# Causal attention: mask for the row-max pass moved from a TensorE matmul to a fused VectorE add-and-reduce

A Trainium2 kernel in raw Bass, reviewed for correctness before it was run.

## The reference

~~~python
import numpy as np
import jax
import jax.numpy as jnp
def _softmax(x, axis=-1):
    return jax.nn.softmax(x, axis=axis)
def _gelu(x):
    return jax.nn.gelu(x, approximate=True)
def _silu(x):
    return jax.nn.silu(x)
def _sigmoid(x):
    return jax.nn.sigmoid(x)
def _layernorm(x, axis=-1, eps=1e-05):
    m = jnp.mean(x, axis=axis, keepdims=True)
    v = jnp.var(x, axis=axis, keepdims=True)
    return (x - m) / jnp.sqrt(v + eps)
def _scatter_add(tgt, idx, src, axis=0):
    return tgt.at[idx].add(src)
def _segment_sum(src, seg, n):
    return jax.ops.segment_sum(src, seg, n)
kernel_name = 'mk_seq_preln_d1_jaxref_r4_b820ba'
def setup_inputs(seed: int=0):
    np.random.seed(seed)
    _w = jnp.asarray
    def _L0_attn_setup():
        import jax, jax.numpy as jnp
        import numpy as np
        B, T, D, H = (4, 512, 256, 16)
        HD = D // H
        NEG = -np.finfo(np.float32).max
        key = jax.random.key(seed)
        ks = jax.random.split(key, 9)
        s = 1.0 / np.sqrt(D)
        return {'x': jax.random.normal(ks[0], (B, T, D), jnp.float32), 'wq': jax.random.normal(ks[1], (D, D), jnp.float32) * s, 'bq': jax.random.normal(ks[2], (D,), jnp.float32) * 0.02, 'wk': jax.random.normal(ks[3], (D, D), jnp.float32) * s, 'bk': jax.random.normal(ks[4], (D,), jnp.float32) * 0.02, 'wv': jax.random.normal(ks[5], (D, D), jnp.float32) * s, 'bv': jax.random.normal(ks[6], (D,), jnp.float32) * 0.02, 'wo': jax.random.normal(ks[7], (D, D), jnp.float32) * s, 'bo': jax.random.normal(ks[8], (D,), jnp.float32) * 0.02}
    _L0_attn_in = _L0_attn_setup()
    def _L0_ffn_setup():
        import jax, jax.numpy as jnp
        import numpy as np
        DIM = 256
        DEPTH = 2
        HEADS = 8
        DIM_HEAD = 64
        WINDOW = 128
        INNER = HEADS * DIM_HEAD
        HID = int(DIM * 4 * 2 / 3)
        B, N = (2, 2048)
        QK_SCALE = 8.0
        def shift_token(t):
            t1, t2 = jnp.split(t, 2, axis=-1)
            t2 = jnp.pad(t2, ((0, 0), (1, 0), (0, 0)))[:, :-1]
            return jnp.concatenate([t1, t2], axis=-1)
        def l2norm(t):
            return t / jnp.clip(jnp.linalg.norm(t, axis=-1, keepdims=True), 1e-12)
        def rotate_half(x):
            x1, x2 = jnp.split(x, 2, axis=-1)
            return jnp.concatenate([-x2, x1], axis=-1)
        def rotary_xpos(q, k):
            n = q.shape[-2]
            half_idx = jnp.arange(0, DIM_HEAD, 2, dtype=jnp.float32)
            inv_freq = 1.0 / 10000.0 ** (half_idx / DIM_HEAD)
            t = jnp.arange(n, dtype=jnp.float32)
            freqs = t[:, None] * inv_freq[None, :]
            freqs = jnp.concatenate([freqs, freqs], axis=-1)
            base = (half_idx + 0.4 * DIM_HEAD) / (1.4 * DIM_HEAD)
            power = (t - n // 2) / float(WINDOW // 2)
            scale = base[None, :] ** power[:, None]
            scale = jnp.concatenate([scale, scale], axis=-1)
            cos, sin = (jnp.cos(freqs), jnp.sin(freqs))
            q = q * cos * scale + rotate_half(q) * sin * scale
            k = k * cos / scale + rotate_half(k) * sin / scale
            return (q, k)
        def local_attention(q, k, v):
            b, h, n, d = q.shape
            w = n // WINDOW
            bq = q.reshape(b, h, w, WINDOW, d) * QK_SCALE
            bk = k.reshape(b, h, w, WINDOW, d)
            bv = v.reshape(b, h, w, WINDOW, d)
            def look_around(t):
                p = jnp.pad(t, ((0, 0), (0, 0), (1, 0), (0, 0), (0, 0)))
                return jnp.concatenate([p[:, :, :w], p[:, :, 1:]], axis=3)
            bk, bv = (look_around(bk), look_around(bv))
            bt = jnp.arange(n).reshape(w, WINDOW)
            btp = jnp.pad(bt, ((1, 0), (0, 0)), constant_values=-1)
            btk = jnp.concatenate([btp[:w], btp[1:]], axis=1)
            sim = jnp.einsum('bhwid,bhwjd->bhwij', bq, bk)
            i = bt[:, :, None]
            j = btk[:, None, :]
            mask = (i < j) | (i > j + WINDOW) | (j == -1)
            sim = jnp.where(mask, -jnp.finfo(sim.dtype).max, sim)
            attn = jax.nn.softmax(sim, axis=-1)
            out = jnp.einsum('bhwij,bhwjd->bhwid', attn, bv)
            return out.reshape(b, h, n, d)
        def _layer(x, wqkv, qs, ksc, wo, lg, lb, w1, b1, w2, b2):
            b, n, _ = x.shape
            h = shift_token(x)
            qkv = h @ wqkv
            q, k, v = jnp.split(qkv, 3, axis=-1)
            to_heads = lambda t: t.reshape(b, n, HEADS, DIM_HEAD).transpose(0, 2, 1, 3)
            q, k, v = (to_heads(q), to_heads(k), to_heads(v))
            q = l2norm(q) * qs
            k = l2norm(k) * ksc
            q, k = rotary_xpos(q, k)
            o = local_attention(q, k, v)
            o = o.transpose(0, 2, 1, 3).reshape(b, n, INNER)
            x = x + o @ wo
            h = shift_token(x)
            mu = h.mean(-1, keepdims=True)
            var = h.var(-1, keepdims=True)
            h = (h - mu) / jnp.sqrt(var + 1e-05) * lg + lb
            h = h @ w1 + b1
            a, g = jnp.split(h, 2, axis=-1)
            h = a * jax.nn.gelu(g, approximate=False)
            x = x + h @ w2 + b2
            return x
        key = jax.random.key(seed)
        ks = jax.random.split(key, 6)
        return {'x': jax.random.normal(ks[0], (B, N, DIM), jnp.float32), 'wqkv': jax.random.normal(ks[1], (DEPTH, DIM, 3 * INNER), jnp.float32) * 0.02, 'q_scale': jnp.ones((DEPTH, DIM_HEAD), jnp.float32), 'k_scale': jnp.ones((DEPTH, DIM_HEAD), jnp.float32), 'wo': jax.random.normal(ks[2], (DEPTH, INNER, DIM), jnp.float32) * 0.02, 'ln_g': jnp.ones((DEPTH, DIM), jnp.float32), 'ln_b': jnp.zeros((DEPTH, DIM), jnp.float32), 'w1': jax.random.normal(ks[3], (DEPTH, DIM, 2 * HID), jnp.float32) * 0.02, 'b1': jnp.zeros((DEPTH, 2 * HID), jnp.float32), 'w2': jax.random.normal(ks[4], (DEPTH, HID, DIM), jnp.float32) * 0.02, 'b2': jnp.zeros((DEPTH, DIM), jnp.float32)}
    _L0_ffn_in = _L0_ffn_setup()
    _d = {'L0_attn_x': _L0_attn_in['x'], 'L0_attn_wq': _L0_attn_in['wq'], 'L0_attn_bq': _L0_attn_in['bq'], 'L0_attn_wk': _L0_attn_in['wk'], 'L0_attn_bk': _L0_attn_in['bk'], 'L0_attn_wv': _L0_attn_in['wv'], 'L0_attn_bv': _L0_attn_in['bv'], 'L0_attn_wo': _L0_attn_in['wo'], 'L0_attn_bo': _L0_attn_in['bo'], 'L0_ffn_wqkv': _L0_ffn_in['wqkv'], 'L0_ffn_q_scale': _L0_ffn_in['q_scale'], 'L0_ffn_k_scale': _L0_ffn_in['k_scale'], 'L0_ffn_wo': _L0_ffn_in['wo'], 'L0_ffn_ln_g': _L0_ffn_in['ln_g'], 'L0_ffn_ln_b': _L0_ffn_in['ln_b'], 'L0_ffn_w1': _L0_ffn_in['w1'], 'L0_ffn_b1': _L0_ffn_in['b1'], 'L0_ffn_w2': _L0_ffn_in['w2'], 'L0_ffn_b2': _L0_ffn_in['b2']}
    _x0 = _d['L0_attn_x']
    _d['L0_attn_x'] = jax.random.normal(jax.random.fold_in(jax.random.key(seed), 1), (4, 1024, 256), dtype=_x0.dtype)
    del _x0
    return _d
def reference(L0_attn_x, L0_attn_wq, L0_attn_bq, L0_attn_wk, L0_attn_bk, L0_attn_wv, L0_attn_bv, L0_attn_wo, L0_attn_bo, L0_ffn_wqkv, L0_ffn_q_scale, L0_ffn_k_scale, L0_ffn_wo, L0_ffn_ln_g, L0_ffn_ln_b, L0_ffn_w1, L0_ffn_b1, L0_ffn_w2, L0_ffn_b2):
    def _L0_attn_ref(x, wq, bq, wk, bk, wv, bv, wo, bo):
        import jax, jax.numpy as jnp
        import numpy as np
        B, T, D, H = (4, 512, 256, 16)
        HD = D // H
        NEG = -np.finfo(np.float32).max
        b, t, d = x.shape
        def proj(w, bias):
            y = x @ w + bias
            return y.reshape(b, t, H, HD).transpose(0, 2, 1, 3)
        q = proj(wq, bq)
        k = proj(wk, bk)
        v = proj(wv, bv)
        scale = 1.0 / np.sqrt(HD).astype(np.float32)
        scores = jnp.einsum('bhqd,bhkd->bhqk', q, k) * scale
        mask = jnp.triu(jnp.full((t, t), NEG, jnp.float32), k=1)
        attn = jax.nn.softmax(scores + mask, axis=-1)
        out = jnp.einsum('bhqk,bhkd->bhqd', attn, v)
        out = out.transpose(0, 2, 1, 3).reshape(b, t, d)
        return out @ wo + bo
    def _L0_ffn_ref(x, wqkv, q_scale, k_scale, wo, ln_g, ln_b, w1, b1, w2, b2):
        import jax, jax.numpy as jnp
        import numpy as np
        DIM = 256
        DEPTH = 2
        HEADS = 8
        DIM_HEAD = 64
        WINDOW = 128
        INNER = HEADS * DIM_HEAD
        HID = int(DIM * 4 * 2 / 3)
        B, N = (2, 2048)
        QK_SCALE = 8.0
        def shift_token(t):
            t1, t2 = jnp.split(t, 2, axis=-1)
            t2 = jnp.pad(t2, ((0, 0), (1, 0), (0, 0)))[:, :-1]
            return jnp.concatenate([t1, t2], axis=-1)
        def l2norm(t):
            return t / jnp.clip(jnp.linalg.norm(t, axis=-1, keepdims=True), 1e-12)
        def rotate_half(x):
            x1, x2 = jnp.split(x, 2, axis=-1)
            return jnp.concatenate([-x2, x1], axis=-1)
        def rotary_xpos(q, k):
            n = q.shape[-2]
            half_idx = jnp.arange(0, DIM_HEAD, 2, dtype=jnp.float32)
            inv_freq = 1.0 / 10000.0 ** (half_idx / DIM_HEAD)
            t = jnp.arange(n, dtype=jnp.float32)
            freqs = t[:, None] * inv_freq[None, :]
            freqs = jnp.concatenate([freqs, freqs], axis=-1)
            base = (half_idx + 0.4 * DIM_HEAD) / (1.4 * DIM_HEAD)
            power = (t - n // 2) / float(WINDOW // 2)
            scale = base[None, :] ** power[:, None]
            scale = jnp.concatenate([scale, scale], axis=-1)
            cos, sin = (jnp.cos(freqs), jnp.sin(freqs))
            q = q * cos * scale + rotate_half(q) * sin * scale
            k = k * cos / scale + rotate_half(k) * sin / scale
            return (q, k)
        def local_attention(q, k, v):
            b, h, n, d = q.shape
            w = n // WINDOW
            bq = q.reshape(b, h, w, WINDOW, d) * QK_SCALE
            bk = k.reshape(b, h, w, WINDOW, d)
            bv = v.reshape(b, h, w, WINDOW, d)
            def look_around(t):
                p = jnp.pad(t, ((0, 0), (0, 0), (1, 0), (0, 0), (0, 0)))
                return jnp.concatenate([p[:, :, :w], p[:, :, 1:]], axis=3)
            bk, bv = (look_around(bk), look_around(bv))
            bt = jnp.arange(n).reshape(w, WINDOW)
            btp = jnp.pad(bt, ((1, 0), (0, 0)), constant_values=-1)
            btk = jnp.concatenate([btp[:w], btp[1:]], axis=1)
            sim = jnp.einsum('bhwid,bhwjd->bhwij', bq, bk)
            i = bt[:, :, None]
            j = btk[:, None, :]
            mask = (i < j) | (i > j + WINDOW) | (j == -1)
            sim = jnp.where(mask, -jnp.finfo(sim.dtype).max, sim)
            attn = jax.nn.softmax(sim, axis=-1)
            out = jnp.einsum('bhwij,bhwjd->bhwid', attn, bv)
            return out.reshape(b, h, n, d)
        def _layer(x, wqkv, qs, ksc, wo, lg, lb, w1, b1, w2, b2):
            b, n, _ = x.shape
            h = shift_token(x)
            qkv = h @ wqkv
            q, k, v = jnp.split(qkv, 3, axis=-1)
            to_heads = lambda t: t.reshape(b, n, HEADS, DIM_HEAD).transpose(0, 2, 1, 3)
            q, k, v = (to_heads(q), to_heads(k), to_heads(v))
            q = l2norm(q) * qs
            k = l2norm(k) * ksc
            q, k = rotary_xpos(q, k)
            o = local_attention(q, k, v)
            o = o.transpose(0, 2, 1, 3).reshape(b, n, INNER)
            x = x + o @ wo
            h = shift_token(x)
            mu = h.mean(-1, keepdims=True)
            var = h.var(-1, keepdims=True)
            h = (h - mu) / jnp.sqrt(var + 1e-05) * lg + lb
            h = h @ w1 + b1
            a, g = jnp.split(h, 2, axis=-1)
            h = a * jax.nn.gelu(g, approximate=False)
            x = x + h @ w2 + b2
            return x
        for l in range(DEPTH):
            x = _layer(x, wqkv[l], q_scale[l], k_scale[l], wo[l], ln_g[l], ln_b[l], w1[l], b1[l], w2[l], b2[l])
        return x
    x = L0_attn_x
    x = x + _L0_attn_ref(_layernorm(x, axis=-1), L0_attn_wq, L0_attn_bq, L0_attn_wk, L0_attn_bk, L0_attn_wv, L0_attn_bv, L0_attn_wo, L0_attn_bo)
    x = x + _L0_ffn_ref(_layernorm(x, axis=-1), L0_ffn_wqkv, L0_ffn_q_scale, L0_ffn_k_scale, L0_ffn_wo, L0_ffn_ln_g, L0_ffn_ln_b, L0_ffn_w1, L0_ffn_b1, L0_ffn_w2, L0_ffn_b2)
    return x
_drawn_inputs = setup_inputs
def setup_inputs(seed=0):
    import zlib
    import numpy as np
    out = dict(_drawn_inputs(seed))
    spreads = {'L0_ffn_q_scale': (1.0, 0.6),
     'L0_ffn_k_scale': (1.0, 0.6),
     'L0_ffn_ln_g': (1.0, 0.6),
     'L0_ffn_ln_b': (0.0, 0.8),
     'L0_ffn_b1': (0.0, 0.8),
     'L0_ffn_b2': (0.0, 0.1)}
    factors = {'L0_attn_bq': 8.0,
     'L0_attn_bk': 8.0,
     'L0_attn_bv': 2.699,
     'L0_attn_bo': 2.947,
     'L0_ffn_wqkv': 3.035,
     'L0_ffn_wo': 2.948}
    for name, (base, spread) in spreads.items():
        noise = np.random.default_rng([zlib.crc32(name.encode()), seed]).standard_normal(out[name].shape)
        drawn = base * np.exp(spread * noise) if base else spread * noise
        out[name] = jnp.asarray(drawn.astype(out[name].dtype))
    for name, factor in factors.items():
        out[name] = (out[name] * factor).astype(out[name].dtype)
    return out
~~~

## The kernel before

This version passed the check below.

Parts that the change does not touch are left out, as marked.

~~~python
import concourse.bass as bass
import numpy as np
from concourse import mybir
from contextlib import ExitStack
F32 = mybir.dt.float32
F32R = mybir.dt.float32r
BF16 = mybir.dt.bfloat16
ALU = mybir.AluOpType
ACT = mybir.ActivationFunctionType
AX = mybir.AxisListType
P = 128
B, T, D = 4, 1024, 256
KD = D // P
NT = T // P
CH = 512
NC = T // CH
TC = CH // P
H1, HD1 = 16, 16
HG = 4
NG = H1 // HG
GF = HG * HD1
VW = 32
TERMS = ((0, 0), (0, 1), (0, 2), (1, 0), (1, 1), (2, 0))
STK = len(TERMS) * HD1
DEPTH, H2, HD2, WIN = 2, 8, 64, 128
INNER = H2 * HD2
HID = int(D * 4 * 2 / 3)
QK_SCALE = 8.0
HT = -(-HID // P)
HL = HID - (HT - 1) * P
GL = P // 2
UT = 2 * HT - 1
DOWN0 = KD * UT * P
WCOLS = DOWN0 + HT * D
EPS = 1e-5
BIG = 3.0e38
# ... lines 37 to 40 left out
class Count:
    def __init__(self, sem, per, credit=0):
        self.sem, self.per, self.credit = sem, per, credit
    def of(self, iteration, item):
        return iteration * self.per + (item + 1 + self.credit)
def wait_apart(eng, passed, sem, value):
    eng.wait_ge(sem, value)
    eng.sem_inc(passed, 1)
def prepare(nc, x_all, ident, neg_half, passed, a):
    with ExitStack() as ctx:
        sb = lambda name, shape, dt=F32: ctx.enter_context(nc.sbuf_tensor(name, shape, dt))
        ps = lambda name, shape: ctx.enter_context(nc.psum_tensor(name, shape, F32))
        sem = lambda name: ctx.enter_context(nc.semaphore(name))
# ... lines 54 to 86 left out
        NI = NC * 2 * KD
# ... lines 88 to 140 left out
        def _(dve):
# ... lines 142 to 148 left out
            def statistics(b, tiles):
                dve.wait_ge(x_in, b * 16 + 16)
                for t in tiles:
                    dve.bn_stats(stats[:, t, :], x_all[:, bass.ds(b * NT + t, 1), :]).then_inc(counted.sem, 1)
            def averages(b):
                wait_apart(dve, passed, counted.sem, counted.of(b, NT - 1))
                for t in range(NT):
                    dve.bn_aggr(mean_var[:, t, :], stats[:, t, :]).then_inc(averaged.sem, 1)
            def take_over(b):
# ... lines 158 to 161 left out
                dve.tensor_copy(rstd[:, :], rstd_next[:, :]).then_inc(moved.sem, 1)
                wait_apart(dve, passed, moved.sem, moved.of(b, 1))
            def normalise(b, t):
                dve.wait_ge(turned_ready.sem, turned_ready.of(b, t - 2))
                dve.tensor_scalar(xn[:, t % 2, :], x_all[:, bass.ds(b * NT + t, 1), :], mean[:, t:t + 1],
                                  rstd[:, t:t + 1], ALU.subtract, ALU.mult).then_inc(xn_ready.sem, 1)
            def copy_v(b, t):
                dve.wait_ge(v_ready.sem, v_ready.of(b, t))
                dve.wait_ge(v_stored[t % 2], b * (16 * NT // 2) + 16 * (t // 2 + 1))
                dve.tensor_tensor(v_out[:, t % 2, :, 0:HD1], v_ps[t % 2][:, 0:D].rearrange("p (h d) -> p h d", h=H1),
                                  b_v[:, :].rearrange("p (h d) -> p h d", h=H1), ALU.add).then_inc(v_copied.sem, 1)
            def high(b, i):
                dve.wait_ge(full_ready.sem, full_ready.of(b, i))
# ... lines 175 to 215 left out
        def _(pool):
            pool.sem_inc(rest_ready.sem, rest_ready.credit)
            def deviations(b):
                pool.wait_ge(averaged.sem, averaged.of(b, NT - 1))
                wait_apart(pool, passed, moved.sem, moved.of(b, -1))
                pool.tensor_scalar(var_eps[:, :], mean_var[:, :, 1], EPS, None, ALU.add).then_inc(var_ready.sem, 1)
                pool.wait_ge(var_ready.sem, var_ready.of(b, 0))
                pool.tensor_tensor(rstd_next[:, :], var_eps[:, :], neg_half[:, 0:NT], ALU.pow).then_inc(rstd_ready.sem, 1)
# ... lines 224 to 236 left out
        def _(act):
# ... lines 238 to 245 left out
            def copy_qk(b, i):
# ... lines 247 to 249 left out
                act.activation(full[:, i % 4, :], qk_ps[i % 2][:, :], ACT.Identity, bias=b_qk[:, m:m + 1],
                               scale=HD1 ** -0.5 if m < KD else 1.0).then_inc(full_ready.sem, 1)
            def batch(b, more):
                for i in range(NI):
# ... lines 254 to 260 left out
            for b in range(B - 1):
                batch(b, True)
            batch(B - 1, False)
        @block.tensor
        def _(pe):
# ... lines 266 to 268 left out
            def turn(b, t):
                pe.wait_ge(xn_ready.sem, xn_ready.of(b, t))
                pe.wait_ge(xn_t_ready.sem, xn_t_ready.of(b, t - 2))
                for k in range(KD):
                    mm = pe.transpose(turned[t % 2][:, k * P:(k + 1) * P], xn[:, t % 2, k * P:(k + 1) * P], ident[:, :])
                mm.then_inc(turned_ready.sem, 1)
            def project_v(b, t):
# ... lines 276 to 301 left out
            for b in range(B - 1):
                batch(b, True)
            batch(B - 1, False)
SETS = [(c, kt) for c in range(NC) for kt in range((c + 1) * TC)]
NS = len(SETS)
DIAGONAL = [n for n, (c, kt) in enumerate(SETS) if kt >= c * TC]
def first_query(c, kt):
    return max(0, kt - c * TC) * P
PIECES = [(qt, k0, min(CH, (qt + 1) * P - k0)) for qt in range(NT) for k0 in range(0, (qt + 1) * P, CH)]
NP = len(PIECES)
SHIFT = 2
SLOTS = 4
SPLIT_SLOT = 1
HALF = HG // 2
SR = SHIFT * HALF * NT
def beside():
    columns = [CH - first_query(*SETS[n]) for n in range(NS) for h in range(HG)]
    pieces, shift, taken, upto, i = [], {}, 0, 0, 0
    for at, cols in enumerate(columns):
        upto += cols * 1.08
        first = i
        while i < NP * HG and taken < upto:
            taken += PIECES[i % NP][2]
            i += 1
            if i == NP * HALF:
                shift[at + 3] = 0
            if i == NP * HG:
                shift[min(at + 3, NS * HG - 1)] = 1
        pieces.append(i - first)
    return pieces, shift
PIECES_AT, SHIFT_AT = beside()
def causal_attention(nc, x_all, ident, ident_b, causal_b, passed, a):
    with ExitStack() as ctx:
        sb = lambda name, shape, dt=F32: ctx.enter_context(nc.sbuf_tensor(name, shape, dt))
        ps = lambda name: ctx.enter_context(nc.psum_tensor(name, [P, CH], F32))
        sem = lambda name: ctx.enter_context(nc.semaphore(name))
        q_stack = sb("q_stack", [P, SLOTS, HG, T], BF16)
        k_stack = sb("k_stack", [P, SLOTS, HG, T], BF16)
        v_sb = sb("v_sb", [P, SLOTS, NT, HG * VW])
        probs = sb("probs", [P, 3, HG, CH])
        piece_negmax = sb("piece_negmax", [P, HG, NP])
        negmax = sb("negmax", [P, HG, NT])
        negmax_parts = sb("negmax_parts", [P, 2, SHIFT, HALF, NT], BF16)
        shift_sb = sb("shift_sb", [SR, 2, P], BF16)
        o_sb = sb("o_sb", [P, NC, CH])
        inv_sum = sb("inv_sum", [P, NC, TC, HG])
        att = sb("att", [P, NC, TC, HG, HD1])
        w_raw = sb("w_raw", [P, WCOLS])
        w_high = sb("w_high", [P, WCOLS])
        b_o = sb("b_o", [P, D])
        bias_in, biased = sem("bias_in"), sem("biased")
        w_zeroed, w_in, w_stored = sem("w_zeroed"), sem("w_in"), sem("w_stored")
        PIECE = WCOLS // 4
        w_high_done = Count(sem("w_high_done"), 4)
        w_low_done = Count(sem("w_low_done"), 4)
        st_ps = [ps(f"st_ps{i}") for i in range(3)]
        s_ps = [ps(f"s_ps{i}") for i in range(3)]
        o_ps, ot_ps = ps("o_ps"), ps("ot_ps")
        shift_ps = ot_ps
        def count(name, items, credit=0):
            return Count(sem(name), SLOTS * items, credit)
        st_ready = count("st_ready", NS * HG)
        exp_done = count("exp_done", NS * HG, 8)
        masked = count("masked", len(DIAGONAL))
        pv_done = count("pv_done", NS, 3)
        s_ready = count("s_ready", NP * HG)
        piece_done = count("piece_done", NP * HG, 3)
        joined = count("joined", 2 * 2)
        parts_done = count("parts_done", 2 * 2)
        shift_ready = count("shift_ready", 2, 2)
        shift_copied = count("shift_copied", 2)
        shift_in = [sem(f"shift_in{i}") for i in range(2)]
# ... lines 374 to 380 left out
        LOAD = 16 * (2 * len(TERMS) + 1)
        block = ctx.enter_context(nc.Block())
        def groups(eng, group, first):
# ... lines 384 to 389 left out
            for s in range(1, SLOTS):
                group((B - 1, s), (B - 1, s - 1), (B - 1, s + 1) if s + 1 < SLOTS else None)
        def shift_there(eng, group, half):
            eng.wait_ge(shift_in[half], (group[0] * SLOTS + group[1]) * (16 * SHIFT) + 16 * SHIFT)
# ... lines 394 to 398 left out
        def _(sp):
            for c in range(NC):
                sp.sem_inc(att_stored[c], 16)
            def load(g):
                slot = g % SLOTS
                if g >= SLOTS:
                    sp.wait_ge(pv_done.sem, when(pv_done, (g // SLOTS - 1, slot), NS, NS - 1))
                for r, (qp, kp) in enumerate(TERMS):
                    for stack, which, part in ((q_stack, 0, qp), (k_stack, 1, kp)):
                        sp.dma_start(stack[r * HD1:(r + 1) * HD1, slot, :, :],
                                     a["qk_scratch"][which, g, part].rearrange("(h d) t -> d h t", d=HD1))\
                            .then_inc(stack_in[slot], 16)
                sp.dma_start(v_sb[:, slot], a["v_scratch"][g]).then_inc(stack_in[slot], 16)
            def store(g, c):
                sp.wait_ge(att_ready.sem, when(att_ready, (g // SLOTS, g % SLOTS), NC, c))
                sp.dma_start(a["att_scratch"][g, c * CH:(c + 1) * CH, :].rearrange("(t p) n -> p t n", p=P),
                             att[:, c].rearrange("p t h d -> p t (h d)")).then_inc(att_stored[c], 16)
            def spread_shift(g, half):
                sp.wait_ge(shift_copied.sem, when(shift_copied, (g // SLOTS, g % SLOTS), 2, half))
                for part in range(SHIFT):
                    sp.dma_start(q_stack[STK + part:STK + part + 1, g % SLOTS, half * HALF:(half + 1) * HALF, :],
                                 shift_sb[part * HALF * NT:(part + 1) * HALF * NT, half, :]).then_inc(shift_in[half], 16)
            def load_ffn_weights(l):
# ... lines 422 to 443 left out
            spread_shift(0, 1)
            store_ffn_weights(0)
            for g in range(B * NG):
                if g >= 1:
                    store(g - 1, 1)
                    if g - 1 + SLOTS < B * NG:
                        load(g - 1 + SLOTS)
                if g + 1 < B * NG:
                    spread_shift(g + 1, 0)
                if g == SPLIT_SLOT + (B - 1) * SLOTS - 2:
                    sp.wait_ge(w_stored, 32)
                    load_ffn_weights(1)
                if g == SPLIT_SLOT + (B - 1) * SLOTS:
                    store_ffn_weights(1)
                store(g, 0)
                if g + 1 < B * NG:
                    spread_shift(g + 1, 1)
            store(B * NG - 1, 1)
            sp.wait_ge(w_stored, 32 * DEPTH)
            for c in range(NC):
                sp.wait_ge(att_stored[c], 16 * (B * NG + 1))
        @block.tensor
        def _(pe):
            for c in (pv_done, shift_ready):
                pe.sem_inc(c.sem, c.credit)
            def loaded(group):
                pe.wait_ge(stack_in[group[1]], group[0] * LOAD + LOAD)
            def score_piece(group, i):
                slot, h, (qt, k0, kw) = group[1], i // NP, PIECES[i % NP]
                pe.wait_ge(piece_done.sem, when(piece_done, group, NP * HG, i - 3))
                last = k0 + kw == (qt + 1) * P
                mm = pe.matmul(s_ps[i % 3][:, 0:kw], q_stack[0:STK, slot, h, qt * P:(qt + 1) * P],
                               k_stack[0:STK, slot, h, k0:k0 + kw], start=True, stop=not last)
                if last:
                    mm = pe.matmul(s_ps[i % 3][:, kw - P:kw], ident_b[:, :], causal_b[:, :], start=False, stop=True)
                mm.then_inc(s_ready.sem, 1)
            def shift_rows(group, half):
                pe.wait_ge(parts_done.sem, when(parts_done, group, 2 * 2, 2 * half + 1))
                pe.matmul(shift_ps[0:SR, 0:P], negmax_parts[:, half].rearrange("p s h t -> p (s h t)"), ident_b[:, :],
                          start=True, stop=True).then_inc(shift_ready.sem, 1)
            def shifted_score(group, i):
                slot, n, h = group[1], i // HG, i % HG
                c, kt = SETS[n]
                q0 = first_query(c, kt)
                if n == 0 and h % HALF == 0:
                    shift_there(pe, group, h // HALF)
                pe.wait_ge(exp_done.sem, when(exp_done, group, NS * HG, i - 3))
                pe.matmul(st_ps[i % 3][:, q0:CH], k_stack[0:STK + SHIFT, slot, h, kt * P:(kt + 1) * P],
                          q_stack[0:STK + SHIFT, slot, h, c * CH + q0:(c + 1) * CH],
                          start=True, stop=True).then_inc(st_ready.sem, 1)
            def add_values(group, n):
                r, slot = group
                c, kt = SETS[n]
                q0 = first_query(c, kt)
                pe.wait_ge(exp_done.sem, when(exp_done, group, NS * HG, n * HG + HG - 1))
                if n in DIAGONAL:
                    pe.wait_ge(masked.sem, when(masked, group, len(DIAGONAL), DIAGONAL.index(n)))
                if kt == 0:
                    pe.wait_ge(o_copied.sem, when(o_copied, group, NC, c - 1))
                for h in range(HG):
                    mm = pe.matmul(o_ps[h * VW:(h + 1) * VW, q0:CH], v_sb[:, slot, kt, h * VW:(h + 1) * VW],
                                   probs[:, n % 3, h, q0:CH], start=kt == 0, stop=kt == (c + 1) * TC - 1,
                                   tile_position=(0, h * VW))
                mm.then_inc(pv_done.sem, 1)
            def turn_output(group, c):
                pe.wait_ge(o_copied.sem, when(o_copied, group, NC, c))
                for j in range(TC):
                    mm = pe.transpose(ot_ps[:, j * P:(j + 1) * P], o_sb[:, c, j * P:(j + 1) * P], ident[:, :])
                mm.then_inc(ot_ready.sem, 1)
            def first(group):
                loaded(group)
                for i in range(NP * HG):
                    score_piece(group, i)
                shift_rows(group, 0)
# ... lines 518 to 520 left out
            def group_work(group, previous, following):
# ... lines 522 to 524 left out
                for i in range(NS * HG):
# ... lines 526 to 534 left out
                    if i % HG == HG - 1:
# ... lines 536 to 542 left out
                        if n == 7:
                            if following:
                                pe.wait_ge(shift_copied.sem, when(shift_copied, following, 2, 0))
                            else:
                                pe.wait_ge(att_ready.sem, when(att_ready, group, NC, -1))
                            turn_output(group, 0)
                if not following:
                    add_values(group, NS - 1)
                    pe.wait_ge(att_ready.sem, when(att_ready, group, NC, 0))
# ... lines 552 to 554 left out
        def _(act):
# ... lines 556 to 567 left out
            def copy_output(group, c):
                act.wait_ge(pv_done.sem, when(pv_done, group, NS, (NS if c else TC) - 1))
                act.copy(o_sb[:, c, :], o_ps[:, :]).then_inc(o_copied.sem, 1)
            def high_parts(l):
                act.wait_ge(w_in, 16 * 6 * (l + 1))
                if l:
                    act.wait_ge(w_stored, 32 * l)
                for i in range(4):
                    cols = slice(i * PIECE, (i + 1) * PIECE)
                    act.copy(as_fast(w_high[:, cols]), w_raw[:, cols]).then_inc(w_high_done.sem, 1)
            def first(group):
                high_parts(0)
                copy_shift(group, 0)
                copy_shift(group, 1)
            def group_work(group, previous, following):
                for i in range(NS * HG):
                    if i == HG + 1 and previous:
                        copy_output(previous, 1)
                    if i == 5 * HG + 1:
                        copy_output(group, 0)
                    exponential(group, i)
                    if splits(group) and i == 4 * HG:
                        high_parts(1)
                    if following and i in SHIFT_AT:
                        copy_shift(following, SHIFT_AT[i])
                if not following:
                    copy_output(group, 1)
            groups(act, group_work, first)
        @block.vector
        def _(dve):
            for c in (piece_done, att_ready):
                dve.sem_inc(c.sem, c.credit)
            def reduce_piece(group, i):
                h, (qt, k0, kw) = i // NP, PIECES[i % NP]
                dve.wait_ge(s_ready.sem, when(s_ready, group, NP * HG, i))
                dve.tensor_reduce(piece_negmax[:, h, i % NP:i % NP + 1], s_ps[i % 3][:, 0:kw], AX.X, ALU.max,
                                  negate=True).then_inc(piece_done.sem, 1)
                if (i + 1) % (NP * HALF) == 0:
                    join(group, h // HALF)
            def join(group, half):
                h = slice(half * HALF, (half + 1) * HALF)
                dve.wait_ge(piece_done.sem, when(piece_done, group, NP * HG, (half + 1) * HALF * NP - 1))
                dve.tensor_copy(negmax[:, h, 0:TC], piece_negmax[:, h, 0:TC]).then_inc(joined.sem, 1)
                dve.tensor_tensor(negmax[:, h, TC:NT], piece_negmax[:, h, TC:NP:2], piece_negmax[:, h, TC + 1:NP:2],
                                  ALU.min).then_inc(joined.sem, 1)
                dve.wait_ge(joined.sem, when(joined, group, 2 * 2, 2 * half + 1))
                dve.wait_ge(shift_ready.sem, when(shift_ready, group, 2, half - 2))
                dve.tensor_copy(negmax_parts[:, half, 0], negmax[:, h, :]).then_inc(parts_done.sem, 1)
                dve.wait_ge(parts_done.sem, when(parts_done, group, 2 * 2, 2 * half))
                dve.tensor_tensor(negmax_parts[:, half, 1], negmax[:, h, :], negmax_parts[:, half, 0],
                                  ALU.subtract).then_inc(parts_done.sem, 1)
            def normalise(group, c):
                ot = ot_ps[:, :].rearrange("p (t h w) -> p t h w", t=TC, h=HG)
                dve.wait_ge(ot_ready.sem, when(ot_ready, group, NC, c))
                dve.reciprocal(inv_sum[:, c], ot[:, :, :, HD1]).then_inc(summed.sem, 1)
                dve.wait_ge(summed.sem, when(summed, group, NC, c))
                dve.wait_ge(att_stored[c], (group[0] * SLOTS + group[1]) * 16 + 16)
                dve.tensor_tensor(att[:, c], ot[:, :, :, 0:HD1],
                                  inv_sum[:, c].unsqueeze(3).to_broadcast([P, TC, HG, HD1]),
                                  ALU.mult).then_inc(att_ready.sem, 1)
            def first(group):
                for i in range(NP * HG):
                    reduce_piece(group, i)
            def group_work(group, previous, following):
                piece = 0
                for i in range(NS * HG):
                    if following:
# ... lines 635 to 639 left out
                    if i == 7 * HG + HG - 1:
                        normalise(group, 0)
                if not following:
                    normalise(group, 1)
            groups(dve, group_work, first)
        @block.gpsimd
        def _(pool):
# ... lines 647 to 650 left out
            pool.wait_ge(w_zeroed, 2)
            pool.memset(k_stack[STK:STK + SHIFT, :, :, :], 1.0).then_inc(shift_ones, 1)
            pool.wait_ge(shift_ones, 1)
            pool.wait_ge(bias_in, 16)
# ... lines 655 to 660 left out
            def group_work(group, previous, following):
                for n in DIAGONAL:
                    q0 = first_query(*SETS[n])
                    wait_apart(pool, passed, exp_done.sem, when(exp_done, group, NS * HG, n * HG + HG - 1))
                    diagonal = probs[:, n % 3, :, q0:q0 + P]
                    pool.affine_select(out=diagonal, in_=diagonal, compare_op=ALU.is_ge, fill=0.0, base=0,
                                       pattern=[[0, HG], [1, P]], channel_multiplier=-1).then_inc(masked.sem, 1)
                    if n == DIAGONAL[TC - 1]:
                        for k in range(2):
                            x_tile = x_all[:, bass.ds((group[0] * SLOTS + group[1]) * 2 + k, 1), :]
                            pool.tensor_tensor(x_tile, x_tile, b_o[:, :].unsqueeze(1), ALU.add).then_inc(biased, 1)
                    if splits(group) and n == DIAGONAL[TC - 1]:
                        low_parts(1)
            groups(pool, group_work, lambda group: low_parts(0))
def project_causal(nc, x_all, ident, neg_half, passed, a):
    with ExitStack() as ctx:
        sb = lambda name, shape, dt=F32: ctx.enter_context(nc.sbuf_tensor(name, shape, dt))
        ps = lambda name: ctx.enter_context(nc.psum_tensor(name, [P, CH], F32))
        sem = lambda name: ctx.enter_context(nc.semaphore(name))
# ... lines 680 to 709 left out
        STAGES_DEEP = 6
# ... lines 711 to 800 left out
        def _(pool):
            def deviation(b, t):
                wait_apart(pool, passed, averaged.sem, averaged.of(b, t))
                pool.tensor_scalar(var_eps[:, t % 2:t % 2 + 1], mean_var[:, t % 4, 1:2], EPS, None, ALU.add)\
                    .then_inc(var_ready.sem, 1)
# ... lines 806 to 814 left out
        def _(dve):
            for c in (x1_ready, xn_ready):
                dve.sem_inc(c.sem, c.credit)
            def residual(b, t):
# ... lines 819 to 821 left out
                dve.tensor_tensor(x1[:, t % 4, :].unsqueeze(1), y_ps[t % 2][:, 0:D].unsqueeze(1),
                                  x_all[:, bass.ds(b * NT + t, 1), :], ALU.add).then_inc(x1_ready.sem, 1)
            def statistics(b, t):
                dve.wait_ge(x1_ready.sem, x1_ready.of(b, t))
                dve.bn_stats(stats[:, t % 2, :], x1[:, t % 4, :]).then_inc(counted.sem, 1)
            def average(b, t):
                wait_apart(dve, passed, counted.sem, counted.of(b, t))
                dve.bn_aggr(mean_var[:, t % 4, :], stats[:, t % 2, :]).then_inc(averaged.sem, 1)
            def normalise(b, t):
# ... lines 831 to 839 left out
PAIRS = H2 // 2
PW = 2 * WIN
WPC = CH // WIN
UNITS = NT * PAIRS
GROUPS = UNITS // 2
AHEAD = 3
PARTS = ((0, 0), (0, 1), (1, 0))
GS = 4
EARLY = 2
VR = 5
OUT_AT, NORM_AT = 5 * PAIRS + 1, 6 * PAIRS
LAST = DEPTH * B - 1
# ... lines 852 to 854 left out
def layers(nc, ident, neg_half, passed, a):
    with ExitStack() as ctx:
        sb = lambda name, shape, dt=F32: ctx.enter_context(nc.sbuf_tensor(name, shape, dt))
        sem = lambda name: ctx.enter_context(nc.semaphore(name))
        count = lambda name, per, credit=0: Count(sem(name), per, credit)
        qkv_ps = ctx.enter_context(nc.psum_tensor("qkv_ps", [P, 3 * CH], F32))
        turn_ps, s0, s1, pt_ps, o_ps = [ctx.enter_context(nc.psum_tensor(n, [P, CH], F32))
# ... lines 862 to 965 left out
        def _(sp):
# ... lines 967 to 976 left out
            def load_ffn_weights(l):
# ... lines 978 to 985 left out
                for dst, src in dmas:
                    sp.dma_start(dst, src, allow_slow_non_contiguous=True).then_inc(ffn_weights_in, 16)
                return 16 * len(dmas)
            def load_x(it):
# ... lines 990 to 1059 left out
        def _(pe):
# ... lines 1061 to 1097 left out
            def scores(it, g):
# ... lines 1099 to 1104 left out
                for h in range(2):
                    for u in (2 * g, 2 * g + 1):
# ... lines 1107 to 1110 left out
                        if h:
                            mm.then_inc(s_ready.sem, 1)
            def project_out(it, c, m):
                if c == 0 and m == 0:
# ... lines 1115 to 1159 left out
            def attention(it):
# ... lines 1161 to 1171 left out
                def spread_sums(w):
                    pe.wait_ge(widened.sem, widened.of(it, w))
                    pe.wait_ge(turn_copied.sem, turn_copied.of(it, 2 * min(w + 2, NT - 1) + 1))
                    for p in range(PAIRS):
                        mm = pe.transpose(turn_ps[:, p * P:(p + 1) * P], inv_wide[:, 2 * p:2 * p + 2, :], ident[:, :])
# ... lines 1177 to 1291 left out
        def _(act):
# ... lines 1293 to 1303 left out
            def copy_turned(it, w, j):
                act.wait_ge(turned.sem, turned.of(it, 2 * w + j))
                if j == 0:
                    act.wait_ge(s_ready.sem, s_ready.of(it, (w - 1) * PAIRS - 1))
                dst = q_t[:, w % 2, :, :] if j == 0 else k_t[:, :, w * P:(w + 1) * P]
                act.copy(dst, turn_ps[:, :].rearrange("p (h t) -> p h t", h=PAIRS)).then_inc(turn_copied.sem, 1)
# ... lines 1310 to 1417 left out
        def _(pool):
# ... lines 1419 to 1434 left out
            def norms(it, w):
                wait_apart(pool, passed, summed.sem, summed.of(it, w))
                pool.tensor_scalar(sum_sq[:, 1, :], sum_sq[:, 0, :], 1e-24, None, ALU.max).then_inc(clamped.sem, 1)
                pool.wait_ge(clamped.sem, clamped.of(it, w))
                pool.tensor_tensor(inv_norm[:, :], sum_sq[:, 1, :], neg_half[:, 0:2 * H2], ALU.pow)\
                    .then_inc(inv_ready.sem, 1)
            def rotate(it, w):
# ... lines 1442 to 1449 left out
                pool.wait_ge(sin_ready.sem, sin_ready.of(it, 4 * w + 3))
                pool.tensor_tensor(rot_c[:, :], rot_c[:, :], rot_s[:, :], ALU.add).then_inc(rot_ready.sem, 1)
            def deviations(it, c):
                t = slice(c * TC, (c + 1) * TC)
                wait_apart(pool, passed, averaged.sem, averaged.of(it, (c + 1) * TC - 1))
                pool.tensor_scalar(var_eps[:, t], mean_var[:, t, 1], EPS, None, ALU.add).then_inc(var_ready.sem, 1)
                pool.wait_ge(var_ready.sem, var_ready.of(it, c))
                pool.tensor_tensor(rstd[:, t], var_eps[:, t], neg_half[:, 0:TC], ALU.pow).then_inc(rstd_ready.sem, 1)
# ... lines 1458 to 1492 left out
        def _(dve):
# ... lines 1494 to 1497 left out
            def sums(it, w):
                dve.wait_ge(squared.sem, squared.of(it, w))
                dve.wait_ge(clamped.sem, clamped.of(it, w - 1))
                dve.tensor_reduce(sum_sq[:, 0, :], heads(squares[:, :]), AX.X, ALU.add).then_inc(summed.sem, 1)
            def unit_vectors(it, w):
                dve.wait_ge(inv_ready.sem, inv_ready.of(it, w))
# ... lines 1504 to 1520 left out
            def mask_scores(it, u):
                k0 = 0 if u // PAIRS else WIN
                for h in range(2):
                    if h == 0:
                        wait_apart(dve, passed, s_ready.sem, s_ready.of(it, u))
                        wait_apart(dve, passed, pt_ready.sem, pt_ready.of(it, u - 4))
                    dve.tensor_tensor_reduce(p_sb[:, u % 4, h, k0:PW], s_ps[u % 2][:, h * PW + k0:(h + 1) * PW],
                                             band[:, k0:PW], 1.0, BIG, ALU.add, ALU.min,
                                             negmax[:, u % 4, h:h + 1]).then_inc(s_masked.sem, 1)
            def residual(it, c, m):
# ... lines 1531 to 1534 left out
                s = slice(m + c * CH, m + (c + 1) * CH)
                dve.tensor_tensor(x_mid[:, m, s], ln_ps[m], x_in[:, m, s], ALU.add).then_inc(mid_ready.sem, 1)
            tile = lambda t: ln_ps[t % TC // 2][:, (t % 2) * D:(t % 2 + 1) * D]
            def statistics(it, c, half):
# ... lines 1539 to 1542 left out
                if half:
                    wait_apart(dve, passed, counted.sem, counted.of(it, (c + 1) * TC - 1))
                    for t in range(c * TC, (c + 1) * TC):
                        dve.bn_aggr(mean_var[:, t, :], stats[:, t, :]).then_inc(averaged.sem, 1)
# ... lines 1547 to 1600 left out
            def feed_forward(it, more):
                def gated(c, j):
# ... lines 1603 to 1605 left out
                    dve.scalar_tensor_tensor(out=slot, in0=up_pair(c, j)[0][0:rows, :], scalar=b_up[0:rows, 0, j:j + 1],
                                             in1=slot, op0=ALU.add, op1=ALU.mult).then_inc(hidden_ready.sem, 1)
                def low(c, j):
                    rows = P if j < HT - 1 else HL
                    dve.wait_ge(hidden_high.sem, hidden_high.of(it, c * HT + j))
                    dve.tensor_tensor(hidden[0:rows, 1, j, :], gate[0:rows, (c * HT + j) % GS, :],
                                      as_float(hidden[0:rows, 0, j, :]), ALU.subtract).then_inc(hidden_split.sem, 1)
                def output(c, m):
                    dve.wait_ge(down_ready.sem, down_ready.of(it, c * KD + m))
                    s = slice(m + c * CH, m + (c + 1) * CH)
                    dve.scalar_tensor_tensor(out=x_mid[:, m, s], in0=pair[c][m][:, :], scalar=b_down[:, m:m + 1],
                                             in1=x_mid[:, m, s], op0=ALU.add, op1=ALU.add).then_inc(out_ready.sem, 1)
                residual(it, 1, 0)
                residual(it, 1, 1)
# ... lines 1620 to 1649 left out
                    if more and j == 4:
                        times_sin(it + 1, 1)
                low(1, HT - 1)
                if more:
                    mask_scores(it + 1, 0)
                    sums(it + 1, 2)
                output(1, 0)
                if more:
                    mask_scores(it + 1, 1)
                output(1, 1)
                if not more:
                    for j in range(2):
                        final_add(it, 1, j, ln_ps[j])
            for w in range(AHEAD):
                sums(0, w)
                if w < AHEAD - 1:
                    unit_vectors(0, w)
                    times_sin(0, w)
            for u in range(EARLY):
                mask_scores(0, u)
            for it in range(LAST):
                attention(it)
                feed_forward(it, True)
            attention(LAST)
            feed_forward(LAST, False)
def build(nc, a):
    with ExitStack() as ctx:
        sb = lambda name, shape, dt=F32: ctx.enter_context(nc.sbuf_tensor(name, shape, dt))
        ident = sb("ident", [P, P])
        ident_b = sb("ident_b", [P, P], BF16)
        causal_b = sb("causal_b", [P, P], BF16)
        neg_half = sb("neg_half", [P, 2 * H2])
        passed = ctx.enter_context(nc.semaphore("passed"))
        zeroed = ctx.enter_context(nc.semaphore("zeroed"))
        drawn = ctx.enter_context(nc.semaphore("drawn"))
        with nc.Block() as block:
            @block.gpsimd
            def _(pool):
                pool.memset(ident[:, :], 0.0).then_inc(zeroed, 1)
                pool.memset(ident_b[:, :], 0.0).then_inc(zeroed, 1)
                pool.memset(causal_b[:, :], 0.0).then_inc(zeroed, 1)
                pool.memset(neg_half[:, :], -0.5).then_inc(zeroed, 1)
                pool.wait_ge(zeroed, 4)
                for m in (ident, ident_b):
                    pool.affine_select(out=m[:, :], in_=m[:, :], compare_op=ALU.not_equal, fill=1.0, base=0,
                                       pattern=[[-1, P]], channel_multiplier=1).then_inc(drawn, 1)
                pool.affine_select(out=causal_b[:, :], in_=causal_b[:, :], compare_op=ALU.is_ge, fill=-1e30, base=0,
                                   pattern=[[-1, P]], channel_multiplier=1).then_inc(drawn, 1)
                pool.wait_ge(drawn, 3)
        with nc.sbuf_tensor("x_all", [P, B * NT, D], F32) as x_all:
            prepare(nc, x_all, ident, neg_half, passed, a)
            causal_attention(nc, x_all, ident, ident_b, causal_b, passed, a)
            project_causal(nc, x_all, ident, neg_half, passed, a)
        layers(nc, ident, neg_half, passed, a)
def rotary_tables():
    f = np.float32
    half = np.arange(0, HD2, 2, dtype=f)
    inv_freq = (f(1.0) / f(10000.0) ** (half / f(HD2))).astype(f)
    t = np.arange(T, dtype=f)
    angle = t[:, None] * inv_freq[None, :]
    base = ((half + f(0.4 * HD2)) / f(1.4 * HD2)).astype(f)
    power = ((t - f(T // 2)) / f(WIN // 2)).astype(f)
    scale = base[None, :] ** power[:, None]
    twice = lambda x: np.concatenate([x, x], axis=-1)
    sign = np.where(np.arange(HD2) < HD2 // 2, f(-1), f(1))
    cos, sin, scale = np.cos(twice(angle)), np.sin(twice(angle)) * sign, twice(scale)
    q = f(-QK_SCALE)
    return np.stack([q * cos * scale, q * sin * scale, cos / scale, sin / scale], axis=1).astype(f)
_NAMES = {"x": "L0_attn_x", "wq": "L0_attn_wq", "bq": "L0_attn_bq", "wk": "L0_attn_wk", "bk": "L0_attn_bk",
          "wv": "L0_attn_wv", "bv": "L0_attn_bv", "wo": "L0_attn_wo", "bo": "L0_attn_bo", "wqkv": "L0_ffn_wqkv",
          "q_scale": "L0_ffn_q_scale", "k_scale": "L0_ffn_k_scale", "wo2": "L0_ffn_wo", "ln_g": "L0_ffn_ln_g",
          "ln_b": "L0_ffn_ln_b", "w1": "L0_ffn_w1", "b1": "L0_ffn_b1", "w2": "L0_ffn_w2", "b2": "L0_ffn_b2"}
def kernel(**inputs):
    import concourse.bacc as bacc
    from concourse.bass_utils import run_bass_kernel_spmd
    nc = bacc.Bacc("TRN2", target_bir_lowering=False, num_devices=1)
    nc.disable_value_cache = True
    arrays = {short: np.ascontiguousarray(inputs[name]) for short, name in _NAMES.items()}
    arrays["rotary"] = rotary_tables()
    a = {n: nc.dram_tensor(f"in_{n}", list(x.shape), mybir.dt.from_np(x.dtype), kind="ExternalInput").ap()
         for n, x in arrays.items()}
    scratch = {"v_scratch": ([B * NG, P, NT, HG * VW], F32), "qk_scratch": ([2, B * NG, 3, GF, T], BF16),
               "att_scratch": ([B * NG, T, GF], F32), "x1_scratch": ([B, T, D], F32), "xt_scratch": ([B, KD, P, T], F32),
               "ffn_weights": ([DEPTH, 2, P, WCOLS], F32)}
    for n, (shape, dt) in scratch.items():
        a[n] = nc.dram_tensor(n, shape, dt, kind="Internal").ap()
    a["out"] = nc.dram_tensor("out", [B, T, D], F32, kind="ExternalOutput").ap()
# ... lines 1737 to 1740 left out
~~~

## The change

The row-maximum pass used to add the causal mask to each diagonal score piece with a second matmul, `ident_b` times `causal_b`, in the same accumulation group. The new version drops that matmul, so each piece is one `start=True, stop=True` matmul. The mask becomes an fp32 tile `causal`, zero except for a triangle in its last 128 columns. VectorE applies it with one `tensor_tensor_reduce` that adds, negates and takes the minimum, leaving the negated row maximum in `piece_negmax`. Pieces away from the diagonal keep the plain `tensor_reduce`.

~~~diff
--- before.py
+++ after.py
@@ -329,9 +329,9 @@
                 shift[min(at + 3, NS * HG - 1)] = 1
         pieces.append(i - first)
     return pieces, shift
 PIECES_AT, SHIFT_AT = beside()
-def causal_attention(nc, x_all, ident, ident_b, causal_b, passed, a):
+def causal_attention(nc, x_all, ident, ident_b, causal, passed, a):
     with ExitStack() as ctx:
         sb = lambda name, shape, dt=F32: ctx.enter_context(nc.sbuf_tensor(name, shape, dt))
         ps = lambda name: ctx.enter_context(nc.psum_tensor(name, [P, CH], F32))
         sem = lambda name: ctx.enter_context(nc.semaphore(name))
@@ -339,8 +339,9 @@
         k_stack = sb("k_stack", [P, SLOTS, HG, T], BF16)
         v_sb = sb("v_sb", [P, SLOTS, NT, HG * VW])
         probs = sb("probs", [P, 3, HG, CH])
         piece_negmax = sb("piece_negmax", [P, HG, NP])
+        seen = sb("seen", [P, 2, CH])
         negmax = sb("negmax", [P, HG, NT])
         negmax_parts = sb("negmax_parts", [P, 2, SHIFT, HALF, NT], BF16)
         shift_sb = sb("shift_sb", [SR, 2, P], BF16)
         o_sb = sb("o_sb", [P, NC, CH])
@@ -470,14 +471,10 @@
                 pe.wait_ge(stack_in[group[1]], group[0] * LOAD + LOAD)
             def score_piece(group, i):
                 slot, h, (qt, k0, kw) = group[1], i // NP, PIECES[i % NP]
                 pe.wait_ge(piece_done.sem, when(piece_done, group, NP * HG, i - 3))
-                last = k0 + kw == (qt + 1) * P
-                mm = pe.matmul(s_ps[i % 3][:, 0:kw], q_stack[0:STK, slot, h, qt * P:(qt + 1) * P],
-                               k_stack[0:STK, slot, h, k0:k0 + kw], start=True, stop=not last)
-                if last:
-                    mm = pe.matmul(s_ps[i % 3][:, kw - P:kw], ident_b[:, :], causal_b[:, :], start=False, stop=True)
-                mm.then_inc(s_ready.sem, 1)
+                pe.matmul(s_ps[i % 3][:, 0:kw], q_stack[0:STK, slot, h, qt * P:(qt + 1) * P],
+                          k_stack[0:STK, slot, h, k0:k0 + kw], start=True, stop=True).then_inc(s_ready.sem, 1)
             def shift_rows(group, half):
                 pe.wait_ge(parts_done.sem, when(parts_done, group, 2 * 2, 2 * half + 1))
                 pe.matmul(shift_ps[0:SR, 0:P], negmax_parts[:, half].rearrange("p s h t -> p (s h t)"), ident_b[:, :],
                           start=True, stop=True).then_inc(shift_ready.sem, 1)
@@ -599,10 +596,14 @@
                 dve.sem_inc(c.sem, c.credit)
             def reduce_piece(group, i):
                 h, (qt, k0, kw) = i // NP, PIECES[i % NP]
                 dve.wait_ge(s_ready.sem, when(s_ready, group, NP * HG, i))
-                dve.tensor_reduce(piece_negmax[:, h, i % NP:i % NP + 1], s_ps[i % 3][:, 0:kw], AX.X, ALU.max,
-                                  negate=True).then_inc(piece_done.sem, 1)
+                result = piece_negmax[:, h, i % NP:i % NP + 1]
+                if k0 + kw == (qt + 1) * P:
+                    dve.tensor_tensor_reduce(seen[:, i % 2, 0:kw], s_ps[i % 3][:, 0:kw], causal[:, CH - kw:CH], -1.0, BIG,
+                                             ALU.add, ALU.min, result).then_inc(piece_done.sem, 1)
+                else:
+                    dve.tensor_reduce(result, s_ps[i % 3][:, 0:kw], AX.X, ALU.max, negate=True).then_inc(piece_done.sem, 1)
                 if (i + 1) % (NP * HALF) == 0:
                     join(group, h // HALF)
             def join(group, half):
                 h = slice(half * HALF, (half + 1) * HALF)
@@ -1676,9 +1677,9 @@
     with ExitStack() as ctx:
         sb = lambda name, shape, dt=F32: ctx.enter_context(nc.sbuf_tensor(name, shape, dt))
         ident = sb("ident", [P, P])
         ident_b = sb("ident_b", [P, P], BF16)
-        causal_b = sb("causal_b", [P, P], BF16)
+        causal = sb("causal", [P, CH])
         neg_half = sb("neg_half", [P, 2 * H2])
         passed = ctx.enter_context(nc.semaphore("passed"))
         zeroed = ctx.enter_context(nc.semaphore("zeroed"))
         drawn = ctx.enter_context(nc.semaphore("drawn"))
@@ -1686,20 +1687,20 @@
             @block.gpsimd
             def _(pool):
                 pool.memset(ident[:, :], 0.0).then_inc(zeroed, 1)
                 pool.memset(ident_b[:, :], 0.0).then_inc(zeroed, 1)
-                pool.memset(causal_b[:, :], 0.0).then_inc(zeroed, 1)
+                pool.memset(causal[:, :], 0.0).then_inc(zeroed, 1)
                 pool.memset(neg_half[:, :], -0.5).then_inc(zeroed, 1)
                 pool.wait_ge(zeroed, 4)
                 for m in (ident, ident_b):
                     pool.affine_select(out=m[:, :], in_=m[:, :], compare_op=ALU.not_equal, fill=1.0, base=0,
                                        pattern=[[-1, P]], channel_multiplier=1).then_inc(drawn, 1)
-                pool.affine_select(out=causal_b[:, :], in_=causal_b[:, :], compare_op=ALU.is_ge, fill=-1e30, base=0,
+                pool.affine_select(out=causal[:, CH - P:CH], in_=causal[:, CH - P:CH], compare_op=ALU.is_ge, fill=-1e30, base=0,
                                    pattern=[[-1, P]], channel_multiplier=1).then_inc(drawn, 1)
                 pool.wait_ge(drawn, 3)
         with nc.sbuf_tensor("x_all", [P, B * NT, D], F32) as x_all:
             prepare(nc, x_all, ident, neg_half, passed, a)
-            causal_attention(nc, x_all, ident, ident_b, causal_b, passed, a)
+            causal_attention(nc, x_all, ident, ident_b, causal, passed, a)
             project_causal(nc, x_all, ident, neg_half, passed, a)
         layers(nc, ident, neg_half, passed, a)
 def rotary_tables():
     f = np.float32
~~~

## The check

The check is the build for the chip, then a run in the instruction-level simulator with its race detector on. The run must end, and the outputs must be finite and agree with the reference within bounds. The ways it can end:

A. it passes
B. a data race: two accesses to the same memory (SBUF, PSUM or DRAM) that nothing orders, a PSUM bank conflict among them
C. a semaphore race: a wait that different increments can meet, or an increment or clear that is not ordered with a wait and can change what the wait sees
D. deadlock or hang: instructions wait on each other for ever, whether the build finds the cycle, the simulator stops, or the run times out
E. NaN or inf turns up in an output or on the way
F. wrong values: finite, but they differ from the reference by more than the check allows
G. a read of memory that was never written or still holds another tile's data, or an access out of bounds
H. the build refuses the kernel: no space, an operand or instruction that the hardware rules do not allow, or a check of the builder such as low-precision accumulation
I. the chip stops the program with an error

## The review, before the run

**Which pieces are masked.** `PIECES` gives NP = 12. Query tiles 0–3 have one piece each, and tiles 4–7 have a 512-wide piece plus a tail. `k0 + kw == (qt + 1) * P` holds for i % 12 in {0,1,2,3,5,7,9,11}. In those pieces the last 128 columns are the diagonal block. `causal[:, CH - kw:CH]` aligns the triangle with them for kw = 128, 256, 384 and 512.

**Mask contents.** The memset covers all 512 columns. The select keeps 0 where p − j ≥ 0 and writes -1e30 where key > query, the correct side. The counts still match: four `zeroed` and three `drawn`. Pool waits for both inside a block that ends before VectorE reads the mask.

**Numerics.** The operand order matches `mask_scores`: output, two inputs, scale, start value, op0, op1, accumulator. If scale multiplies the result of op0, the row gives min(-(s + mask)) = -max(s + mask), and masked entries become +1e30, below BIG = 3e38. If scale reached only `in0`, or skipped the reduction, the minimum of a row with masked entries would be about -1e30. Every exponential of such a row would then be zero and `reciprocal` would give inf. The only earlier use has scale 1.0, so nothing visible settles this. The natural reading is the good one.

**PSUM `s_ps[i % 3]`.** One writer, PE, waits `piece_done` for i - 3. One reader, VectorE, waits `s_ready` for i. Both branches of `reduce_piece` increment `piece_done` once, and `score_piece` increments `s_ready` once. Totals stay at 48 per group, so the credit of 3 still fits. The matmul writes exactly the 0:kw that is read.

**`piece_negmax`.** `join` still waits for the last `piece_done` of its half before reading. The accumulator slice is [P, 1], like `negmax[:, u % 4, h:h + 1]` in the existing call.

**`seen`, least trusted.** Nothing reads it; VectorE alone writes it, alternating on `i % 2`. Before piece i, the wait on `s_ready(i)` proves `piece_done(i - 3)` only. Pieces 0 and 2, 1 and 3, 3 and 5, 5 and 7, and so on share a slot at distance 2. No semaphore separates those two writes; three slots would have closed the gap.

What remains is VectorE's own order. The Trainium skill's page "VectorE: DVE Perf Modes" describes a drain after each op. It reports same-engine read-after-write as the unsafe case and says the vendor's back end skips the semaphore on ordered same-engine edges. Two writes with no reader should therefore be accepted. A detector that demands a semaphore for every overlapping pair would report a race here.

**Wait style.** `mask_scores` uses `wait_apart` before the same instruction, while `reduce_piece` uses plain `wait_ge`. If the builder could not attach a wait to this instruction, the build would refuse it. However, `affine_select` is preceded by `wait_apart` in the attention code and by plain `wait_ge(zeroed, 4)` in `build`, so the idiom is not a fixed rule.

**Operands.** There is one PSUM input and one SBUF input, both starting at partition 0. This respects the limit of one PSUM tensor input.

**Space.** `seen` adds 4 KiB per partition and `causal` adds 1.75 KiB net. The attention phase comes to roughly 186 KiB of about 208 KiB usable: two 32 KiB stacks, `x_all` 32, `probs` 24, `v_sb` 16, the weights 34, and small tiles. `layers` carries only the extra 1.75 KiB. Its allocations are not shown.

**Deadlock.** No wait was added and no increment removed, so the PE–VectorE cycle is unchanged. PE does less work.

Chances: A 0.54, B 0.24, C 0.01, D 0.02, E 0.05, F 0.04, G 0.01, H 0.08, I 0.01.

Forecast: A

## The result

The version failed with a data race.

~~~text
RaceCondition: Single-core race (core 0)
WRITE(seen) without proper synchronization with prior op WRITE(seen) which is DVE instruction #235, but this WRITE is only synchronized with DVE instructions through #234.
Prior Instruction I-8286 : DVE TENSOR_TENSOR_REDUCE_ADD_MIN wait:S[s_ready]>=1 out=[dt.float32@seen_set:[[1024, 128], [1, 128]], dt.float32@piece_negmax_set:[[48, 128], [1, 1]]] in=[dt.float32@s_ps0_set:[[512, 128], [1, 128]], dt.float32@causal_set+384:[[512, 128], [1, 128]], 300000000000000000000000000000000000000, -1] isa_opcode=174 verify=True op_name=TENSOR_TENSOR_REDUCE_ADD_MIN rd1_en=True subdim=0 shape=CustomDveShape.TTSS imm2=0.0 row=1 perf_max=0 stateful=False 
Current Instruction I-8290 : DVE TENSOR_TENSOR_REDUCE_ADD_MIN wait:S[s_ready]>=3 out=[dt.float32@seen_set:[[1024, 128], [1, 384]], dt.float32@piece_negmax_set+2:[[48, 128], [1, 1]]] in=[dt.float32@s_ps2_set:[[512, 128], [1, 384]], dt.float32@causal_set+128:[[512, 128], [1, 384]], 300000000000000000000000000000000000000, -1] isa_opcode=174 verify=True op_name=TENSOR_TENSOR_REDUCE_ADD_MIN rd1_en=True subdim=0 shape=CustomDveShape.TTSS imm2=0.0 row=1 perf_max=0 stateful=False 
~~~

## The repair

A later version passed the same check. Against the failing version:

~~~diff
--- before.py
+++ after.py
@@ -334,19 +334,19 @@
     with ExitStack() as ctx:
         sb = lambda name, shape, dt=F32: ctx.enter_context(nc.sbuf_tensor(name, shape, dt))
         ps = lambda name: ctx.enter_context(nc.psum_tensor(name, [P, CH], F32))
         sem = lambda name: ctx.enter_context(nc.semaphore(name))
         q_stack = sb("q_stack", [P, SLOTS, HG, T], BF16)
         k_stack = sb("k_stack", [P, SLOTS, HG, T], BF16)
         v_sb = sb("v_sb", [P, SLOTS, NT, HG * VW])
         probs = sb("probs", [P, 3, HG, CH])
         piece_negmax = sb("piece_negmax", [P, HG, NP])
-        seen = sb("seen", [P, 2, CH])
+        seen = sb("seen", [P, 3, CH])
         negmax = sb("negmax", [P, HG, NT])
         negmax_parts = sb("negmax_parts", [P, 2, SHIFT, HALF, NT], BF16)
         shift_sb = sb("shift_sb", [SR, 2, P], BF16)
         o_sb = sb("o_sb", [P, NC, CH])
         inv_sum = sb("inv_sum", [P, NC, TC, HG])
         att = sb("att", [P, NC, TC, HG, HD1])
         w_raw = sb("w_raw", [P, WCOLS])
         w_high = sb("w_high", [P, WCOLS])
         b_o = sb("b_o", [P, D])
@@ -593,19 +593,19 @@
         @block.vector
         def _(dve):
             for c in (piece_done, att_ready):
                 dve.sem_inc(c.sem, c.credit)
             def reduce_piece(group, i):
                 h, (qt, k0, kw) = i // NP, PIECES[i % NP]
                 dve.wait_ge(s_ready.sem, when(s_ready, group, NP * HG, i))
                 result = piece_negmax[:, h, i % NP:i % NP + 1]
                 if k0 + kw == (qt + 1) * P:
-                    dve.tensor_tensor_reduce(seen[:, i % 2, 0:kw], s_ps[i % 3][:, 0:kw], causal[:, CH - kw:CH], -1.0, BIG,
+                    dve.tensor_tensor_reduce(seen[:, i % 3, 0:kw], s_ps[i % 3][:, 0:kw], causal[:, CH - kw:CH], -1.0, BIG,
                                              ALU.add, ALU.min, result).then_inc(piece_done.sem, 1)
                 else:
                     dve.tensor_reduce(result, s_ps[i % 3][:, 0:kw], AX.X, ALU.max, negate=True).then_inc(piece_done.sem, 1)
                 if (i + 1) % (NP * HALF) == 0:
                     join(group, h // HALF)
             def join(group, half):
                 h = slice(half * HALF, (half + 1) * HALF)
                 dve.wait_ge(piece_done.sem, when(piece_done, group, NP * HG, (half + 1) * HALF * NP - 1))
                 dve.tensor_copy(negmax[:, h, 0:TC], piece_negmax[:, h, 0:TC]).then_inc(joined.sem, 1)
~~~

## Which parts matter

Each of these was run through the same check:

- only the part of the repair at lines 343 to 343 (from `seen = sb("seen", [P, 2, CH])`) of the failing version: failed with a data race, as before
- only the part of the repair at lines 602 to 602 (from `dve.tensor_tensor_reduce(seen[:, i % 2, 0:kw], s_ps[i % 3][:, 0:kw], c`) of the failing version: was refused by the build ("IndexError: index 2 for dimension 1 is out of range [0, 2) for [128, 2, 512]. Note bass does not support negative indexing. /   line 645, in _: groups(dve, group_work, first) /   line 385, in groups: first((0, 0))")

## Why

**The lines.** The change gives `tensor_tensor_reduce` a full-size output that nothing needs:

`dve.tensor_tensor_reduce(seen[:, i % 2, 0:kw], s_ps[i % 3][:, 0:kw], causal[:, CH - kw:CH], -1.0, BIG,`

The wanted result is the accumulator, `result`. The elementwise output still has to land somewhere. It goes into a two-slot ring, `seen = sb("seen", [P, 2, CH])`. The handshake around it is three deep.

**The ordering that exists.** Before piece i, VectorE waits for `s_ready` of i. PE raises that after `score_piece` i, which waited for `piece_done` of `i - 3`. So a VectorE instruction for piece i is known to follow piece i - 3 and everything before it. By that wait alone it is not known to follow pieces i - 2 or i - 1; just after `join`, which waits on `piece_done` itself, more is proved. With slot `i % 2`, the previous user of the slot can be piece i - 2, which is inside the unordered window.

**Tying the message to trips.** The prior instruction waits `S[s_ready]>=1`, reads `s_ps0` and `causal_set+384`, and writes 128 columns. That is piece 0, with kw = 128 and CH - kw = 384.

The current one waits `S[s_ready]>=3`, reads `s_ps2` and `causal_set+128`, and writes 384 columns and `piece_negmax_set+2`. That is piece 2, with kw = 384. Both have `i % 2 == 0` and start at the beginning of `seen`, so columns 0–127 overlap.

For piece 2, PE's wait is on item -1. By the form of `Count.of` that value is the credit of 3, which `dve.sem_inc(c.sem, c.credit)` supplies before any piece. The body of `when` is left out, so this reading rests on `Count.of`. It fits the message: VectorE's write for piece 2 is "only synchronized with DVE instructions through #234", and piece 0 is #235.

The checker does not take VectorE's program order as ordering two writes to the same bytes. Other pairs at distance 2, such as 1 and 3 or 3 and 5, lack a semaphore within the printed lines of `first` in the same way. The tool reported only the first pair.

**The repair.** It changes two lines. Line 343 makes the ring `[P, 3, CH]`. Line 602 indexes it with `i % 3`. The previous possible user of a slot is now piece i - 3, whose `piece_done` increment sits on the very instruction that writes `seen`. The chain is: write of piece i - 3, `piece_done`, PE's wait, matmul i, `s_ready`, write of piece i.

If piece i - 3 was not masked, an earlier masked user is ordered too, because its increment is counted before that one. A group has 48 pieces, a multiple of 3, so the slots line up across groups as well.

This cures the fault rather than silencing the check: a real semaphore path now orders the two writes. No wait or increment was added.

**Both lines are needed.** The run with line 343 alone failed with the same race, since a third slot that is never indexed changes nothing. The run with line 602 alone was refused by the build with "IndexError: index 2 for dimension 1 is out of range [0, 2)". No line of the repair is unrelated.

Keeping two slots and waiting on `piece_done` of `i - 2` before the write should also order the pair; not run.

**The rest of the change.** The mask tile, the -1.0 scale, the BIG start value and the dropped matmul remain in the passing version, so none of them was at fault.

## On a chip

Probably only the checker objects: in the code shown `seen` is never read, and each piece's maximum goes to its own column of `piece_negmax`, so the order of two writes to `seen` cannot reach an output. This rests on the code; no run on a chip is shown, and nothing shown measures two unordered VectorE writes to the same bytes.

## The review in hindsight

The review found the place and the cause. It named `seen` as least trusted, worked out that `s_ready(i)` proves only `piece_done(i - 3)`, listed pieces 0 and 2 as sharing a slot, and said that three slots would close the gap. It then chose A, with 0.24 on B.

The step that went wrong is "Two writes with no reader should therefore be accepted." It assumed that VectorE's program order counts as ordering for a write after a write. The Trainium skill's page "VectorE: DVE Perf Modes" does not support that. It calls the drain a start-to-start gap and not a data-visibility fence, says that a next op that is not held starts earlier, and names ordered edges as the exception without saying that write after write is one of them.

The code pointed the other way. The kernel takes semaphore waits between instructions of one engine, as in `dve.wait_ge(joined.sem, ...)` in `join` and `pool.wait_ge(zeroed, 4)` before `affine_select` rewrites the tiles just set. Those cases also read what was written, so they are hints and not proof. The mismatch itself was plain: `s_ps[i % 3]` beside `seen[:, i % 2, ...]`, under a wait for `i - 3`.

The doubts about scale and wait style are answered by the results. The tool text shows the instruction carrying its `s_ready` wait, and the passing version keeps -1.0.

## What to carry to other kernels

When a fused reduce replaces a plain one, treat its throwaway elementwise output as a buffer like any other and ask what orders two writes to one slot. Compare the ring's depth with the distance that the waits prove: a wait that proves only piece i - 3 does not order the writes in a ring of two slots. Program order on one engine did not satisfy this race detector, even for two writes that nobody reads. Change the allocation and the index together, since either alone failed here.
